# A change to a kernel

A Trainium2 kernel in raw Bass. Each change is traced through the code before it is run; then its result is given, and at the end why.

## The inputs

From the reference program:

~~~python
kernel_name = 'mk_decoder_postln_d4_seqx_r8_cb5e9e'
~~~

The reference program's inputs, by name, type and shape:

~~~text
x: float32 [32, 128, 128]
ctx_768: float32 [32, 77, 96]
mask_BxS_bf1: bool [32, 128]
mask_BxS2_bf1: bool [32, 77]
L0_attn_W_Q: float32 [32, 128, 32]
L0_attn_W_K: float32 [32, 128, 32]
L0_attn_W_V: float32 [256, 128, 1]
L0_attn_W_O: float32 [256, 1, 128]
L0_attn_b_Q: float32 [32, 32]
L0_attn_b_K: float32 [32, 32]
L0_attn_b_V: float32 [256, 1]
L0_attn_virtual_k: float32 [16, 32, 32]
L0_attn_virtual_v: float32 [16, 256, 1]
L0_xattn_Wq: float32 [128, 512]
L0_xattn_Wk: float32 [96, 512]
L0_xattn_Wv: float32 [96, 512]
L0_xattn_Wo: float32 [512, 128]
L0_xattn_bo: float32 [128]
L0_ffn_norm_scale: float32 [128]
L0_ffn_gate_w: float32 [128, 8]
L0_ffn_gate_b: float32 [8]
L0_ffn_mlp1_w: float32 [8, 128, 512]
L0_ffn_mlp1_b: float32 [8, 512]
L0_ffn_mlp2_w: float32 [8, 256, 128]
L0_ffn_mlp2_b: float32 [8, 128]
L1_attn_Wq: float32 [128, 128]
L1_attn_bq: float32 [128]
L1_attn_Wk: float32 [128, 128]
L1_attn_bk: float32 [128]
L1_attn_Wv: float32 [128, 128]
L1_attn_bv: float32 [128]
L1_attn_Wo: float32 [128, 128]
L1_attn_bo: float32 [128]
L1_xattn_w_q: float32 [128, 128]
L1_xattn_b_q: float32 [128]
L1_xattn_w_k: float32 [96, 128]
L1_xattn_b_k: float32 [128]
L1_xattn_w_v: float32 [96, 128]
L1_xattn_b_v: float32 [128]
L1_xattn_w_o: float32 [128, 128]
L1_xattn_b_o: float32 [128]
L1_ffn_router_w: float32 [128, 8]
L1_ffn_w1: float32 [8, 128, 128]
L1_ffn_w2: float32 [8, 128, 128]
L1_ffn_shared_gate_up: float32 [128, 256]
L1_ffn_shared_down: float32 [128, 128]
L1_ffn_shared_gate_w: float32 [128, 1]
L2_attn_Wq: float32 [128, 1024]
L2_attn_Wk: float32 [128, 1024]
L2_attn_Wv: float32 [128, 1024]
L2_attn_Wg: float32 [128, 1024]
L2_attn_bg: float32 [1024]
L2_attn_Wo: float32 [1024, 128]
L2_attn_ln1_w: float32 [128]
L2_attn_ln1_b: float32 [128]
L2_attn_ln2_w: float32 [128]
L2_attn_ln2_b: float32 [128]
L2_attn_W1: float32 [128, 512]
L2_attn_b1: float32 [512]
L2_attn_W2: float32 [512, 128]
L2_attn_b2: float32 [128]
L2_xattn_Wq: float32 [128, 128]
L2_xattn_Wk: float32 [96, 128]
L2_xattn_Wv: float32 [96, 128]
L2_xattn_W_film_in: float32 [128, 256]
L2_xattn_b_film_in: float32 [256]
L2_xattn_W_film_out: float32 [128, 256]
L2_xattn_b_film_out: float32 [256]
L2_xattn_g_norm_in: float32 [128]
L2_xattn_b_norm_in: float32 [128]
L2_xattn_g_norm_out: float32 [128]
L2_xattn_b_norm_out: float32 [128]
L2_xattn_g_ffn: float32 [128]
L2_xattn_b_ffn: float32 [128]
L2_xattn_W1: float32 [128, 512]
L2_xattn_b1: float32 [512]
L2_xattn_W2: float32 [512, 128]
L2_xattn_b2: float32 [128]
L2_xattn_log_dt: float32 [128]
L2_xattn_A_re: float32 [128, 64]
L2_xattn_A_im: float32 [128, 64]
L2_xattn_C_re: float32 [128, 64]
L2_xattn_C_im: float32 [128, 64]
L2_xattn_D_skip: float32 [128]
L2_xattn_mod_gate: float32 []
L2_ffn_Wg: float32 [128, 8]
L2_ffn_W1: float32 [8, 128, 512]
L2_ffn_b1: float32 [8, 512]
L2_ffn_W2: float32 [8, 512, 128]
L2_ffn_b2: float32 [8, 128]
L3_attn_Wq: float32 [128, 128]
L3_attn_bq: float32 [128]
L3_attn_Wk: float32 [128, 128]
L3_attn_bk: float32 [128]
L3_attn_Wv: float32 [128, 128]
L3_attn_bv: float32 [128]
L3_xattn_Wq: float32 [128, 128]
L3_xattn_bq: float32 [128]
L3_xattn_Wk: float32 [128, 96]
L3_xattn_bk: float32 [128]
L3_xattn_Wv: float32 [128, 96]
L3_xattn_bv: float32 [128]
L3_xattn_Wo: float32 [128, 128]
L3_xattn_bo: float32 [128]
L3_ffn_scale: float32 [128]
L3_ffn_centroids: float32 [8, 128]
L3_ffn_up_w: float32 [8, 128, 512]
L3_ffn_down_w: float32 [8, 256, 128]
~~~

## The kernel

This version passes the check below. Parts that the changes do not touch are left out, as marked.

~~~python
import math
from collections import namedtuple
from contextlib import ExitStack, contextmanager
import concourse.bass as bass
from concourse import mybir
ACT = mybir.ActivationFunctionType
ALU = mybir.AluOpType
AXX = mybir.AxisListType.X
F32 = mybir.dt.float32
U8 = mybir.dt.uint8
BF16 = mybir.dt.bfloat16
B_ALL = 32
P = 128
NB = 8
GB = 4
NG = NB // GB
GT = GB * P
L = 77
# ... lines 19 to 22 left out
def sublayer(nc, names):
    with ExitStack() as ctx:
        sems = {}
        nums = []
        for n in names.split():
            h = ctx.enter_context(nc.semaphore(f"{n}_{nc.next_id()}"))
            sems[n] = h
            nums.append(h.num)
        yield namedtuple("Semaphores", sems)(**sems), ctx
        nums.sort()
        first = prev = nums[0]
        for v in nums[1:] + [None]:
            if v is None or v != prev + 1:
                nc.gpsimd.sem_clear(range(first, prev + 1))
                first = v
            prev = v
        nc.all_engine_barrier()
def bc(ap, shape):
    return ap.broadcast_to(shape)
def pe_transpose4(nc, tiles, bank, ident):
    for j, t in enumerate(tiles):
        ins = nc.tensor.transpose(bank[:, j * P:(j + 1) * P], t, ident)
    return ins
def dve_ln_stats(nc, dve, E, s, k, src):
    st, mv = E.ln_stats[k % 8], E.ln_mv[k % 8]
    for b in range(GB):
        ins = nc.vector.bn_stats(st[:, b, :], src[:, b, :])
# ... lines 50 to 52 left out
        ins = nc.vector.bn_aggr(mv[:, b, :], st[:, b, :])
    ins.then_inc(s.ln_var, 1)
def dve_ln_apply(nc, dve, E, s, k, src, dst, scale=None, shift=None):
    mv, rstd = E.ln_mv[k % 8], E.ln_rstd[k % 8]
# ... lines 57 to 60 left out
        ins = nc.vector.tensor_scalar(dst[:, b, :], src[:, b, :], mv[:, b, 0:1], rstd[:, b:b + 1],
                                      ALU.subtract, ALU.mult)
# ... lines 63 to 65 left out
        ins = nc.vector.tensor_tensor(dst, dst, bc(scale.unsqueeze(1), [P, GB, P]), ALU.mult)
        ins.then_inc(s.ln_core, 1)
        dve.wait_ge(s.ln_core, 2 * k + 2)
        ins = nc.vector.tensor_tensor(dst, dst, bc(shift.unsqueeze(1), [P, GB, P]), ALU.add)
    return ins
def dve_layernorm(nc, dve, E, s, k, src, dst, scale=None, shift=None):
# ... lines 72 to 75 left out
def act_layernorm(nc, act, E, s, k):
    act.wait_ge(s.ln_var, k + 1)
    nc.scalar.activation(E.ln_std[k % 8][:], E.ln_mv[k % 8][:, :, 1], ACT.Sqrt,
                         bias=E.eps5[:]).then_inc(s.ln_std, 1)
def act_rstd(nc, act, E, s, k):
    act.wait_ge(s.ln_var, k + 1)
    nc.scalar.activation(E.ln_std[k % 8][:], E.ln_mv[k % 8][:, :, 1], ACT.Ln, bias=E.eps5[:]).then_inc(s.ln_std, 1)
    act.wait_ge(s.ln_std, k + 1)
    nc.scalar.activation(E.ln_rstd[k % 8][:], E.ln_std[k % 8][:], ACT.Exp, scale=-0.5).then_inc(s.ln_rstd, 1)
def dve_ln_scale(nc, dve, E, s, k, src, dst):
    mv, rstd = E.ln_mv[k % 8], E.ln_rstd[k % 8]
    dve.wait_ge(s.ln_rstd, k + 1)
    for b in range(GB):
        ins = nc.vector.tensor_scalar(dst[:, b, :], src[:, b, :], mv[:, b, 0:1], rstd[:, b:b + 1], ALU.subtract, ALU.mult)
    return ins
# ... lines 91 to 98 left out
LN = " ln_stats ln_var ln_std ln_rstd ln_core"
def grp(x, g):
    return x[:, g * GB:(g + 1) * GB, :]
def alloc_common(nc, ctx, E):
    def t(n, s, d=F32):
        return ctx.enter_context(nc.sbuf_tensor(n, s, d))
    E.x_all = t("x_res", [P, B_ALL, P]); E.ctx_all = t("ctx_T", [DC, B_ALL, L])
    E.vmask_all = t("vmask8", [P, B_ALL, L], U8); E.tmask_all = t("tmask8", [P, B_ALL], U8)
    E.act_warm = t("act_warm", [P, 1])
    E.ln_stats = [t(f"ln_stats{i}", [P, GB, 6]) for i in range(8)]
    E.ln_mv = [t(f"ln_mv{i}", [P, GB, 2]) for i in range(8)]
    E.ln_std = [t(f"ln_std{i}", [P, GB]) for i in range(8)]
    E.ln_rstd = [t(f"ln_rstd{i}", [P, GB]) for i in range(8)]
    E.ps = ctx.enter_context(nc.psum_tensor("banks", [P, 8, 512], F32))
    def scratch(c):
        return lambda n, s: c.enter_context(nc.sbuf_tensor(f"{n}_{nc.next_id()}", s, F32))
    E.scratch = scratch
def l0_attn(nc, E):
    W, PS = E.w, E.ps
    NB = B_ALL
    H, D, DV, VK = 32, 32, 8, 16
    K = P + VK
    BV = H * 32
    SHIFT = [p if p % 16 >= 8 else p + 8 for p in range(32)]
    NJ = H * D // P
    NR = H // 8
    N = NB * NR
    PB = 2
# ... lines 127 to 133 left out
    def due(n):
        return [(item, n // NPR + 1) for item in TAKE[n % NPR]] if n // NPR + 1 < NP else []
    with sublayer(nc, "cst vkc one xt_ps xt kq_ps raw flip0 flip1 cosm sinm rot v_ps v s_ps mx sub_a sub ex pt_ps pt z_ps shuf lnz rz zt o_ps res" + LN) as (s, ctx):
        sb = E.scratch(ctx)
# ... lines 138 to 140 left out
        VZ = sb("VZ", [P, 2, PB * BV + 16])
        SM = sb("SM", [P, 3, 9, P]); MX = sb("MX", [P, 2, 4, 2])
        PT = sb("PT", [P, 2, 9, P])
        RZ = sb("RZ", [P, 2, 2, P]); ZT = sb("ZT", [P, 4, 2, P])
# ... lines 145 to 168 left out
        def z_of(m):
            return PS[:, 6 + m % 2, 0:2 * P].rearrange("p (r q) -> p r q", r=2)
        def value_window(p, b, r, i, a):
            at = b * BV + 32 * (8 * r + 2 * i + a) + 16 * (1 - a)
            return VZ[:, p % 2, at:at + 32]
        def o_of(t):
            return PS[:, 0, 384:384 + P]
        with nc.Block() as block:
            @block.tensor
            def _(pe):
# ... lines 179 to 216 left out
                def weights_T(n, c):
                    item = f"T{c}"
# ... lines 219 to 249 left out
                for n in range(N + NR + 1):
# ... lines 251 to 256 left out
                    elif n % NR == 0:
                        pe.wait_ge(s.sub, N)
# ... lines 259 to 279 left out
            def _(act):
                nc.scalar.preload_act_table_set(EXP_LN)
                def take(item, p):
                    if item == "V":
                        return
                    bank = ring(item, p)
                    if item == "X":
                        act.wait_ge(s.xt_ps, p + 1)
                        if p >= 2:
                            act.wait_ge(s.kq_ps, 8 * (p - 1))
                            act.wait_ge(s.v_ps, p - 1)
                        nc.scalar.copy(XT[:, p % 2, :], bank[:, 0:PTOK]).then_inc(s.xt, 1)
                        return
                    r, a = int(item[1]), int(item[0] == "Q")
# ... lines 294 to 298 left out
                    bias = W.bq if a else W.bk
                    for jj in range(2):
                        ins = nc.scalar.activation(RAW[:, q % 2, a, jj, :], bank[:, jj * PTOK:(jj + 1) * PTOK], ACT.Identity,
                                                   bias=bias[:, 2 * r + jj:2 * r + jj + 1])
                    ins.then_inc(s.raw, 1)
                def invert(m):
                    act.wait_ge(s.shuf, m + 1)
                    nc.scalar.activation(RZ[:, m % 2], RZ[:, m % 2], ACT.Ln).then_inc(s.lnz, 1)
                    act.wait_ge(s.lnz, m + 1)
                    nc.scalar.activation(RZ[:, m % 2], RZ[:, m % 2], ACT.Exp, scale=-1.0).then_inc(s.rz, 1)
                def weights(k):
                    n, c = k // 3, k % 3
                    act.wait_ge(s.pt_ps, k + 1)
                    if c == 0 and n >= 2:
                        act.wait_ge(s.z_ps, n - 1)
                    nc.scalar.copy(PT[:, n % 2, 3 * c:3 * c + 3, :].rearrange("p h q -> p (h q)"), ring(f"T{c}", n)[:, 0:3 * P]).then_inc(s.pt, 1)
                for item in FIRST:
                    take(item, 0)
                for n in range(N + 8):
# ... lines 318 to 321 left out
                    if 1 <= n <= N:
                        act.wait_ge(s.sub, n)
                        nc.scalar.activation(SM[:, (n - 1) % 3], SM[:, (n - 1) % 3], ACT.Exp, scale=SCALE).then_inc(s.ex, 1)
                    if live:
                        weights(3 * (n - 2) + 2)
                    for item, p in due(n):
                        take(item, p)
                    if n >= 3 and n % 2 == 1 and (n - 3) // 2 < HALVES:
                        invert((n - 3) // 2)
                    if n >= GB * NR + 6 and (n - GB * NR - 6) % (GB * NR) == 0:
                        act_rstd(nc, act, E, s, (n - GB * NR - 6) // (GB * NR))
            @block.gpsimd
            def _(pool):
                for p in range(2):
                    nc.gpsimd.tensor_copy(KT[:, p, :, :, P:K], bc(W.vk.unsqueeze(2), [P, NJ, PB, VK])).then_inc(s.vkc, 1)
                nc.gpsimd.memset(VZ[:], 0.0).then_inc(s.one, 1)
                pool.wait_ge(s.one, 1)
                for p in range(2):
                    nc.gpsimd.memset(VZ[:, p, 0:PB * BV].rearrange("p (h e) -> p h e", e=32)[:, :, 24:32], 1.0).then_inc(s.one, 1)
                for q in range(NP * NR):
                    p, r = q // NR, q % NR
                    pool.wait_ge(s.raw, 2 * q + 2)
                    if p >= 2:
                        pool.wait_ge(s.s_ps, NPR * (p - 1))
# ... lines 346 to 355 left out
            def _(dve):
                nc.vector.tensor_copy(MASK[:], bc(E.causal.unsqueeze(1), [P, 2, K]))
                nc.vector.tensor_copy(IDB[:], E.ident).then_inc(s.cst, 1)
                def values(p):
                    dve.wait_ge(s.v_ps, p + 1)
                    if p == 0:
                        dve.wait_ge(s.one, 3)
                    if p >= 2:
                        dve.wait_ge(s.z_ps, NPR * (p - 1))
                    nc.vector.tensor_tensor(VZ[:, p % 2, 0:PB * BV].rearrange("p (b h e) -> p b h e", b=PB, e=32)[:, :, :, 16:24],
                                            ring("V", p).rearrange("p (b h d) -> p b h d", b=PB, d=DV),
                                            bc(W.bv.rearrange("p (h d) -> p h d", d=DV).unsqueeze(1), [P, PB, H, DV]), ALU.add).then_inc(s.v, 1)
                def turn(q):
                    dve.wait_ge(flips[q % 2], 128 * (q // 2 + 1))
                    f = FL[:, q % 2].rearrange("p a j (b q) -> p (a j b) q", b=PB)
                    nc.vector.tensor_tensor(f, f, bc(E.sin.unsqueeze(1), [P, 8, P]), ALU.mult).then_inc(s.sinm, 1)
                def residual(t):
                    if t >= NB:
                        return
                    dve.wait_ge(s.o_ps, t + 1)
                    nc.vector.tensor_tensor(E.x[:, t, :], o_of(t), E.x[:, t, :], ALU.add).then_inc(s.res, 1)
                def softmax_in(n):
                    sc = PS[:, 0:4, 0:2 * K].rearrange("p i (a k) -> p i a k", k=K)
                    dve.wait_ge(s.s_ps, n + 1)
# ... lines 380 to 385 stand in the diff
                    nc.vector.tensor_tensor(SM[:, n % 3, 0, :].rearrange("p (i a k) -> p i a k", i=4, a=2), sc[:, :, :, P:K],
                                            bc(MX[:, n % 2].unsqueeze(3), [P, 4, 2, VK]), ALU.subtract)
                    main = SM[:, n % 3, 1:9, :].rearrange("p (a i) k -> p i a k", a=2)
                    for h, done in ((0, s.sub_a), (2, s.sub)):
                        nc.vector.tensor_tensor(main[:, h:h + 2], sc[:, h:h + 2, :, 0:P], bc(MX[:, n % 2, h:h + 2].unsqueeze(3), [P, 2, 2, P]),
                                                ALU.subtract).then_inc(done, 1)
                def spread(m):
                    dve.wait_ge(s.z_ps, 2 * m + 2)
                    nc.vector.stream_shuffle(RZ[:, m % 2], z_of(m), SHIFT).then_inc(s.shuf, 1)
                def normalise(m):
                    dve.wait_ge(s.rz, m + 1)
                    if m >= 4:
                        dve.wait_ge(s.o_ps, m // 2 - 1)
                    nc.vector.tensor_tensor(ZT[:, m % 4], z_of(m), RZ[:, m % 2], ALU.mult).then_inc(s.zt, 1)
                values(0)
                for n in range(N + 8):
                    if n < NR:
                        turn(n)
                    if n < N:
                        softmax_in(n)
                    elif n % NR == 0:
                        residual(n // NR - 2)
                    if n >= 4 and n % 2 == 0 and (n - 4) // 2 < HALVES:
# ... lines 409 to 417 stand in the diff
                        turn(NR * (n // NPR) + 3)
                    if n >= GB * NR + 5 and (n - GB * NR - 5) % (GB * NR) == 0:
                        g = (n - GB * NR - 5) // (GB * NR)
                        dve.wait_ge(s.res, GB * (g + 1))
                        dve_ln_stats(nc, dve, E, s, g, grp(E.x, g))
                    if n >= GB * NR + 7 and (n - GB * NR - 7) % (GB * NR) == 0:
                        g = (n - GB * NR - 7) // (GB * NR)
                        dve_ln_scale(nc, dve, E, s, g, grp(E.x, g), grp(E.x, g))
def l0_xattn(nc, E, prefetch=()):
    W, PS = E.w, E.ps
    H, D = 8, 64
    NJ = H * D // P
# ... lines 430 to 433 left out
    with sublayer(nc, "xt_ps xt u_ps ua ud vz pz rb s_ps mx sub ex sm rz nm pt_ps pt zt_ps zt o_ps res w_ld" + LN) as (s, ctx):
        sb = E.scratch(ctx)
        QT = sb("QT", [P, NJ, NB * P]); KT = sb("KT", [P, NJ, NB, 2, L]); VA = sb("VA", [P, NB, H * D])
        MX = sb("MX", [P, 2, H]); SM = sb("SM", [P, 3, H, L]); SU = sb("SU", [P, 2, H]); RZ = sb("RZ", [P, 2, H])
        PT = sb("PT", [P, 2, H, P]); ZT = sb("ZT", [P, 2, NJ * P])
        XB = E.r
# ... lines 440 to 454 left out
        with nc.Block() as block:
            @block.sync
            def _(sp):
                for dst, src in prefetch:
                    sp.dma_start(dst, src).then_inc(s.w_ld, 16)
                if prefetch:
                    sp.wait_ge(s.w_ld, 16 * len(prefetch))
            @block.tensor
            def _(pe):
                for g in range(NG):
                    pe_transpose4(nc, [E.x[:, g * GB + b, :] for b in range(GB)], PS[:, 4 + g, :], E.ident).then_inc(s.xt_ps, 1)
# ... lines 466 to 479 left out
                def scores(t):
                    if t >= 2:
                        pe.wait_ge(s.sub, t - 1)
# ... lines 483 to 485 left out
                    ins.then_inc(s.s_ps, 1)
                def transposes(t):
                    pe.wait_ge(s.nm, t + 1)
                    for a in range(2):
                        k = 2 * t + a
                        if k >= 2:
                            pe.wait_ge(s.pt, k - 1)
                        for h in range(4):
                            ins = nc.tensor.transpose(PS[0:L, 4 + a, h * P:(h + 1) * P], SM[:, t % 3, 4 * a + h, :], E.ident)
                        ins.then_inc(s.pt_ps, 1)
                def mix(t):
                    if t >= 1:
                        pe.wait_ge(s.zt, t)
                    for a in range(2):
                        pe.wait_ge(s.pt, 2 * t + a + 1)
                        for h in range(4 * a, 4 * a + 4):
                            ins = nc.tensor.matmul(PS[h % 2 * D:(h % 2 + 1) * D, 6, h // 2 * P:(h // 2 + 1) * P], VA[:, t, h * D:(h + 1) * D],
                                                   PT[:, t % 2, h, :], start=True, stop=True)
                    ins.then_inc(s.zt_ps, 1)
                def project(t):
                    pe.wait_ge(s.zt, t + 1)
                    if t >= 1:
                        pe.wait_ge(s.res, t)
                    for j in range(NJ):
                        ins = nc.tensor.matmul(PS[:, 7, 0:P], ZT[:, t % 2, j * P:(j + 1) * P], W.wo[:, j, :], start=j == 0, stop=j == NJ - 1)
                    ins.then_inc(s.o_ps, 1)
# ... lines 512 to 521 left out
            def _(act):
                act_table(nc, E, ACT.Exp)
                for g in range(NG):
                    act.wait_ge(s.xt_ps, g + 1)
                    nc.scalar.copy(E.xt[:, g * GT:(g + 1) * GT], PS[:, 4 + g, :]).then_inc(s.xt, 1)
# ... lines 527 to 534 left out
                for i in range(NB + 2):
                    t = i - 2
                    if t >= 0:
                        for a in range(2):
                            act.wait_ge(s.pt_ps, 2 * t + a + 1)
                            if a == 0 and t >= 2:
                                act.wait_ge(s.zt_ps, t - 1)
                            nc.scalar.copy(PT[0:L, t % 2, 4 * a:4 * a + 4, :].rearrange("p h q -> p (h q)"), PS[0:L, 4 + a, :]).then_inc(s.pt, 1)
                    if i < NB:
                        act.wait_ge(s.sub, i + 1)
                        nc.scalar.activation(SM[:, i % 3], SM[:, i % 3], ACT.Exp, scale=float(D) ** -0.5).then_inc(s.ex, 1)
                    if i == NB - 1:
                        act_layernorm(nc, act, E, s, 0)
                    if t >= 0:
                        act.wait_ge(s.zt_ps, t + 1)
                        if t >= 2:
                            act.wait_ge(s.o_ps, t - 1)
# ... lines 552 to 605 left out
def moe(nc, E, kind, prefetch=(), store=None):
    W, PS = E.w, E.ps
    NB = B_ALL
    NG = NB // GB
# ... lines 610 to 616 left out
    S = 2 * NL
    units = [(e, 2 * gp + i) for gp in range(NPAIR) for e in range(NL) for i in range(2)]
    U = len(units)
    PB = 2 * GB
# ... lines 621 to 642 left out
    with sublayer(nc, "rm_stats rm_var rm_m2 rm_ms rm_std rm_rstd tn two xt_ps xt cn cn_ps cn_row lg_ps lg lgz m8 m8m rep sel sub ex "
                      "selx den rden wt wt_ps wtT_ps wtT b2_ps accb b1 "
                      "xo xo2 w_ld st h_ps act_done dve_h glu sig gl2 y_ps yw acc badd f_st rm_var2 f_var f_ln f_rs f_nm gate1 gate2 ws") as (s, ctx):
        sb = E.scratch(ctx)
# ... lines 647 to 679 left out
        with nc.Block() as block:
            @block.tensor
            def _(pe):
# ... lines 683 to 769 left out
                def bias(gp):
# ... lines 771 to 807 left out
            def _(act):
# ... lines 809 to 869 left out
                for u, (e, g) in enumerate(units):
                    if u >= 2 and kind in ("gelu", "silu"):
                        act.wait_ge(s.y_ps, u - 1)
                    if kind == "gelu":
                        for j in range(4):
                            act.wait_ge(s.h_ps, first[u] + j + 1)
                            ins = nc.scalar.activation(HT[:, u % 2, j, :], PS[:, (first[u] + j) % 4, :], ACT.Gelu,
                                                       bias=W.b1[:, e, j:j + 1]).then_inc(s.act_done, 1)
# ... lines 878 to 1181 left out
def l1_attn(nc, E):
    W, PS = E.w, E.ps
    H, D = 16, 8
    NG = B_ALL // GB
    KW = P + 1
    NW = P + H
    with sublayer(nc, "xt_ps xt q_ps k_ps v_ps mq rq kb mk eq ek qf kf v one kv_ps ks kvd n_ps den rz zn zt_ps zt o_ps rb res nb" + LN) as (s, ctx):
        sb = E.scratch(ctx)
        XT = sb("XT", [P, 2, GT]); EQ = sb("EQ", [P, 2, GT]); EK = sb("EK", [P, 2, GT]); KB = sb("KB", [P, 2, GT]); QF = sb("QF", [P, 2, GT]); KF = sb("KF", [P, 2, GT])
        V = sb("V", [P, 2, GB, KW]); KVD = sb("KVD", [P, 2, GB, NW]); KS = sb("KS", [P, 2, GB]); NB_Q = sb("NBQ", [P, 1])
# ... lines 1192 to 1196 left out
        with nc.Block() as block:
# ... lines 1198 to 1263 left out
            def _(act):
                nc.scalar.preload_act_table_set(EXP_LN)
                act.wait_ge(s.nb, 1)
                for i in range(-1, NG + 2):
                    g = i + 1
                    if g < NG:
                        act.wait_ge(s.xt_ps, g + 1)
                        if g >= 2:
                            act.wait_ge(s.v_ps, g - 1)
                        nc.scalar.copy(XT[:, g % 2, :], bank_xt).then_inc(s.xt, 1)
                    if 1 <= i <= NG:
                        t = i - 1
                        act.wait_ge(s.zt_ps, t + 1)
                        if t >= 2:
                            act.wait_ge(s.o_ps, t - 1)
                        nc.scalar.copy(ZT[:, t % 2].rearrange("p b q -> p (b q)"), bank_xt).then_inc(s.zt, 1)
                    if g < NG:
                        act.wait_ge(s.q_ps, g + 1)
                        if g >= 2:
                            act.wait_ge(s.qf, g - 1)
                        nc.scalar.activation(EQ[:, g % 2, :], bank_q, ACT.Relu, scale=-1.0, bias=NB_Q[:]).then_inc(s.mq, 1)
                        if g >= 2:
                            act.wait_ge(s.n_ps, g - 1)
                        nc.scalar.activation(QF[:, g % 2, :], bank_q, ACT.Relu, bias=W.bq).then_inc(s.rq, 1)
# ... lines 1288 to 1295 left out
                    if 2 <= i:
                        act_rstd(nc, act, E, s, i - 2)
            @block.gpsimd
            def _(pool):
                nc.gpsimd.memset(V[:, :, :, P:KW], 1.0).then_inc(s.one, 1)
                for g in range(NG):
                    pool.wait_ge(s.xt_ps, g + 1)
                    nc.gpsimd.tensor_tensor(grp(E.x, g), grp(E.x, g), bc(W.bo.unsqueeze(1), [P, GB, P]), ALU.add).then_inc(s.rb, 1)
            @block.vector
            def _(dve):
                def keys(g):
                    dve.wait_ge(s.k_ps, g + 1)
# ... lines 1308 to 1319 left out
                def values(g):
                    dve.wait_ge(s.v_ps, g + 1)
                    if g == 0:
                        dve.wait_ge(s.one, 1)
                    if g >= 2:
                        dve.wait_ge(s.kv_ps, g - 1)
                    nc.vector.tensor_tensor(V[:, g % 2, :, 0:P], bank_v.rearrange("p (b d) -> p b d", b=GB),
                                            bc(W.bv.unsqueeze(1), [P, GB, P]), ALU.add).then_inc(s.v, 1)
# ... lines 1328 to 1337 left out
                def normalise(g):
                    dve.wait_ge(s.n_ps, g + 1)
                    nc.vector.tensor_scalar(DEN[:, g % 2], nd[:, :, :, P:NW], 1e-6, None, ALU.add).then_inc(s.den, 1)
                    dve.wait_ge(s.den, g + 1)
                    nc.vector.reciprocal(RZ[:, g % 2], DEN[:, g % 2]).then_inc(s.rz, 1)
                    dve.wait_ge(s.rz, g + 1)
                    if g >= 2:
                        dve.wait_ge(s.zt_ps, g - 1)
                    for a in range(2):
                        ins = nc.vector.tensor_tensor(ZN[:, g % 2, 2 * a:2 * a + 2, :].rearrange("p b (h d) -> p b h d", d=D),
                                                      nd[:, a, :, 0:P].rearrange("p b (h d) -> p b h d", d=D),
                                                      bc(RZ[:, g % 2, a].unsqueeze(3), [P, 2, H, D]), ALU.mult)
                    ins.then_inc(s.zn, 1)
                def residual(g):
                    dve.wait_ge(s.o_ps, g + 1)
                    dve.wait_ge(s.rb, g + 1)
                    nc.vector.tensor_tensor(grp(E.x, g), bank_o.rearrange("p (b d) -> p b d", b=GB), grp(E.x, g), ALU.add).then_inc(s.res, 1)
                nc.vector.tensor_scalar(NB_Q[:], W.bq, -1.0, None, ALU.mult).then_inc(s.nb, 1)
                for i in range(-1, NG + 2):
                    if 0 <= i < NG:
                        mask(i)
                    if i + 1 < NG:
                        keys(i + 1)
                        values(i + 1)
# ... lines 1362 to 1364 left out
                    if 0 <= i < NG:
                        normalise(i)
                    if 1 <= i <= NG:
                        dve.wait_ge(s.res, i)
                        dve_ln_stats(nc, dve, E, s, i - 1, grp(E.x, i - 1))
                    if 2 <= i:
                        dve_ln_scale(nc, dve, E, s, i - 2, grp(E.x, i - 2), grp(E.x, i - 2))
def xattn16(nc, E, prefetch=()):
    W, PS = E.w, E.ps
    NB = B_ALL
    NG = NB // GB
    H, D = 16, 8
    CG = GB * L
# ... lines 1378 to 1390 stand in the diff
            if i >= 2:
                order += [("T", 4 * (i - 2) + a) for a in range(4)]
            if i // GB + 1 < NG:
                order.append(("XKVQ"[i % GB], i // GB + 1))
        place = {item: k for k, item in enumerate(order)}
        def bank_of(kind, n):
            return PS[:, 4 + place[kind, n] % 2, :]
        def bank_free(pe, kind, n):
            k = place[kind, n] - 2
            if k >= 0:
                before, m = order[k]
# ... lines 1402 to 1409 stand in the diff
            at = b * BV + 32 * h + PAD - D * (h % 4)
            return VZ[:, g % 2, at:at + 32]
        with nc.Block() as block:
            @block.tensor
            def _(pe):
                def unit(g, u):
                    kind = "XKVQ"[u]
                    bank = bank_of(kind, g)
                    bank_free(pe, kind, g)
                    if kind == "X":
                        pe_transpose4(nc, [E.x[:, g * GB + b, :] for b in range(GB)], bank, E.ident).then_inc(s.xt_ps, 1)
                    elif kind == "K":
                        nc.tensor.matmul(bank[:, 0:CG], W.wk, E.ctxT[:, g * GB:(g + 1) * GB, :].rearrange("c b l -> c (b l)"),
                                         start=True, stop=True).then_inc(s.k_ps, 1)
                    elif kind == "V":
                        for b in range(GB):
                            ins = nc.tensor.matmul(bank[0:L, b * P:(b + 1) * P], E.ctxT[:, g * GB + b, :], W.wv, start=True, stop=True)
                        ins.then_inc(s.v_ps, 1)
                    else:
                        pe.wait_ge(s.xt, g + 1)
                        nc.tensor.matmul(bank, W.wq, XT[:, g % 2, :], start=True, stop=True).then_inc(s.q_ps, 1)
                def scores(t):
                    g, b = t // GB, t % GB
                    if b == 0:
                        pe.wait_ge(s.q, g + 1)
                        pe.wait_ge(s.kd, g + 1)
                    if t >= 1:
                        pe.wait_ge(s.sub, t)
                    for c in range(4):
                        ins = nc.tensor.matmul(PS[:, c, 0:TAIL], QT[32 * c:32 * (c + 1), g % 2, b * P:(b + 1) * P],
                                               KD[32 * c:32 * (c + 1), g % 2, b].rearrange("p i l -> p (i l)"), start=True, stop=True)
                    ins.then_inc(s.s_ps, 1)
# ... lines 1442 to 1448 stand in the diff
                    ins.then_inc(s.pt_ps, 1)
                def mix(t, a):
                    g, b = t // GB, t % GB
                    pe.wait_ge(s.pt, 4 * t + a + 1)
                    if a == 0:
                        pe.wait_ge(s.one, 1)
# ... lines 1455 to 1466 stand in the diff
                    pe.wait_ge(s.zt, t + 1)
                    nc.tensor.matmul(o_of(t), ZT[:, t % 2, :], W.wo, start=True, stop=True).then_inc(s.o_ps, 1)
                for u in range(4):
                    unit(0, u)
                for i in range(NB + 3):
                    if i < NB:
                        scores(i)
                    t = i - 2
                    if 0 <= t < NB:
                        weights_T(t, 0)
                        weights_T(t, 1)
# ... lines 1478 to 1490 left out
            def _(act):
                nc.scalar.preload_act_table_set(EXP_LN)
                def unit(g, u):
                    bank = bank_of("XKVQ"[u], g)
                    if u == 0:
                        act.wait_ge(s.xt_ps, g + 1)
                        if g >= 2:
                            act.wait_ge(s.q_ps, g - 1)
                        nc.scalar.copy(XT[:, g % 2, :], bank).then_inc(s.xt, 1)
                    elif u == 1:
                        act.wait_ge(s.k_ps, g + 1)
                        if g >= 2:
                            act.wait_ge(s.kd, g - 1)
                        nc.scalar.activation(KT[:, g % 2].rearrange("p b l -> p (b l)"), bank[:, 0:CG], ACT.Identity, bias=W.bk).then_inc(s.k, 1)
                    elif u == 3:
                        act.wait_ge(s.q_ps, g + 1)
                        if g >= 2:
                            act.wait_ge(s.s_ps, GB * (g - 1))
# ... lines 1509 to 1515 stand in the diff
                            k = 4 * t + a
                            act.wait_ge(s.pt_ps, k + 1)
                            if a == 0 and t >= 2:
                                act.wait_ge(s.z_ps, t - 1)
                            nc.scalar.copy(PT[:, t % 2, a].rearrange("p c q -> p (c q)"), bank_of("T", k)[0:L, :]).then_inc(s.pt, 1)
                    if i // GB + 1 < NG:
                        unit(i // GB + 1, i % GB)
                    if i < NB:
# ... lines 1524 to 1538 stand in the diff
                    if g >= 2:
# ... lines 1540 to 1545 stand in the diff
                    sp.dma_start(dst, src).then_inc(s.w_ld, 16)
                if prefetch:
                    sp.wait_ge(s.w_ld, 16 * len(prefetch))
            @block.vector
            def _(dve):
                def values(g):
                    dve.wait_ge(s.v_ps, g + 1)
                    if g == 0:
                        dve.wait_ge(s.one, 1)
                    if g >= 2:
                        dve.wait_ge(s.z_ps, GB * (g - 1))
# ... lines 1557 to 1562 stand in the diff
                        t = i - 4
                        dve.wait_ge(s.o_ps, t + 1)
# ... lines 1565 to 1570 stand in the diff
                        nc.vector.tensor_reduce(MX[:, i % 2, :].rearrange("p (a h) -> p a h", a=4), sc, AXX, ALU.max).then_inc(s.mx, 1)
                        dve.wait_ge(s.mx, i + 1)
                        if i >= 3:
                            dve.wait_ge(s.pt_ps, 4 * (i - 2))
                        nc.vector.tensor_tensor(SM[:, i % 3].rearrange("p (a h) l -> p a h l", a=4), sc,
                                                bc(MX[:, i % 2, :].rearrange("p (a h) -> p a h", a=4).unsqueeze(3), [P, 4, 4, L]),
                                                ALU.subtract).then_inc(s.sub, 1)
                    if i >= 7 and (i - 7) % GB == 0:
                        g = (i - 7) // GB
                        dve.wait_ge(s.res, GB * (g + 1))
# ... lines 1581 to 1597 stand in the diff
    W, PS = E.w, E.ps
    NG = B_ALL // GB
    D, C, NJ = 64, 64, 8
    HD = 2 * NJ * D
    HALF = NJ * D
    CLIP = -math.log(1e6 - 1.0)
    ORDER = [("st", 0), ("ap", 0), ("X", 0)]
    for c in range(-2, B_ALL):
        for n, t in (("G", c + 2), ("QS", c), ("K1", c + 2), ("T1", c + 1), ("e", c + 2), ("K2", c + 2), ("T2", c + 1), ("l", c + 2), ("ES", c + 1),
                     ("ss", c + 2), ("O", c), ("r", c + 2), ("DF", c + 1), ("V", c + 2), ("n", c + 2), ("SC", c + 1), ("OUT", c), ("rt", c + 2)):
            if 0 <= t < B_ALL:
                ORDER.append((n, t))
# ... lines 1610 to 1614 left out
    with sublayer(nc, "pair st var lnv rs nm xn xt gb u eg lg lm sq1 sq2 c1 c2 ss1 ss2 ssm lss rn n1 n2 va exs kqd rt dece dec t1 t2 qdt at s1 "
                      "o1 ot res") as (s, ctx):
        sb = E.scratch(ctx)
        ST = sb("ST", [P, GB, 6]); MV = sb("MV", [P, GB, 2]); LV = sb("LV", [P, GB]); RS = sb("RS", [P, GB]); NM = sb("NM", [P, GB])
# ... lines 1619 to 1636 left out
        def freed(eng, n, t):
# ... lines 1638 to 1645 left out
            elif n == "V":
# ... lines 1647 to 1662 left out
            else:
                eng.wait_ge(s.res, t + 1)
        with nc.Block() as block:
            @block.tensor
            def _(pe):
                for k, (n, t) in enumerate(UNITS):
# ... lines 1669 to 1671 left out
                    if n in ("G", "K1", "K2", "V"):
# ... lines 1673 to 1688 left out
                    elif n == "V":
# ... lines 1690 to 1926 left out
def l2_tail(nc, E, A, M, u_dram, fo_dram):
    PS = E.ps
    NG = B_ALL // GB
    H, D, TOP = 4, 32, 32
# ... lines 1931 to 1945 left out
    with sublayer(nc, "st_a var_a ln_a rs_a nm_a xn st_o var_o ln_o rs_o nm_o ex_ st_i var_i ln_i rs_i nm_i xi "
                      "prep mb tm tx xt hid h_ps y_ps rx0 rx res te xe k_ps k v_ps v q_ps q s_ps sc m8 wk sub ex nx den rden wh aw a_ps at "
                      "c_ps ct f_ps fc fb u1 u2 aff su0 su1 sf0 sf1") as (s, ctx):
        sb = E.scratch(ctx)
# ... lines 1950 to 1987 left out
        with nc.Block() as block:
# ... lines 1989 to 2075 left out
            def _(act):
# ... lines 2077 to 2082 left out
                def apply(kind, g, dst, src, done):
                    c, _, _, _, _, nm = ln[kind]
# ... lines 2085 to 2158 left out
            def _(pool):
                def shift(kind, g):
                    c, _, _, _, rs, nm = ln[kind]
# ... lines 2162 to 2194 left out
            def _(dve):
                def stats(kind, g, src):
                    c, st, var, _, _, nm = ln[kind]
# ... lines 2198 to 2277 left out
def s4d_kernel(nc, E, k_dram, prefetch=()):
    W, PS = E.w, E.ps
    NA, NJ = 8, 16
# ... lines 2281 to 2283 left out
    with sublayer(nc, "dt dta ph0 ph kk kr r1 r2 rc er era si q1 q2 q3 q4 q5 q6 sin1 exp1 prod pq z m1 m2 g0 g k_ps ks0 ks1 zero k_st w_ld") as (s, ctx):
        sb = E.scratch(ctx)
# ... lines 2286 to 2291 left out
        KS = sb("KS", [NA, P, NJ]); ZERO = sb("ZERO", [P, P])
# ... lines 2293 to 2431 left out
    PS = E.ps
# ... lines 2433 to 2436 left out
        sb = E.scratch(ctx)
# ... lines 2438 to 2504 left out
    W, PS = E.w, E.ps
    NG = B_ALL // GB
# ... lines 2507 to 2515 left out
        sb = E.scratch(ctx)
# ... lines 2517 to 2680 left out
def l3_attn(nc, E):
    W, PS = E.w, E.ps
    NG = B_ALL // GB
    AW = P + 1
    with sublayer(nc, "xt_ps xt q_ps q k_ps k v_ps v one s_ps mx sub ex pt_ps pt z_ps rz res" + LN) as (s, ctx):
        sb = E.scratch(ctx)
        XT = sb("XT", [P, 2, GT]); QT = sb("QT", [P, 2, GT]); KT = sb("KT", [P, 2, GT]); VA = sb("VA", [P, 3, GB, AW])
        MX = sb("MX", [P, 2, GB]); SM = sb("SM", [P, 2, GB, P]); PT = sb("PT", [P, 2, GB, P]); RZ = sb("RZ", [P, 2, GB])
        bank_s, bank_x, bank_t, bank_q, bank_k, bank_v = [PS[:, n, :] for n in range(6)]
        zs = PS[:, 6:8, 0:2 * AW].rearrange("p a (b k) -> p a b k", b=2)
        with nc.Block() as block:
# ... lines 2692 to 2776 left out
            def _(dve):
                def values(g):
                    dve.wait_ge(s.v_ps, g + 1)
                    if g == 0:
                        dve.wait_ge(s.one, 1)
                    if g >= 3:
                        dve.wait_ge(s.z_ps, g - 2)
                    nc.vector.tensor_tensor(VA[:, g % 3, :, 0:P], bank_v.rearrange("p (b d) -> p b d", b=GB),
                                            bc(W.bv.unsqueeze(1), [P, GB, P]), ALU.add).then_inc(s.v, 1)
# ... lines 2786 to 2835 left out
        E = Environment()
        E.weights = {}
# ... lines 2838 to 2879 left out
        E.ident, E.ones_row, E.eps5, E.eps6, E.one = c["ident"], c["ones_row"], c["eps5"], c["eps6"], c["one"]
        E.ln2_20, E.headmask, E.flip, E.mask4 = c["ln2_20"], c["headmask"], c["flip"], c["mask4"]
        c, later = consts(top, "a_")
        E.blockmask = c["blockmask"]
        E.gla_sum, E.gla_after, E.gla_upto, E.gla_tril = c["gla_sum"], c["gla_after"], c["gla_upto"], c["gla_tril"]
# ... lines 2885 to 2930 left out
        E.r_all = region[:, RESID:RESID + B_ALL * P].rearrange("p (b d) -> p b d", b=B_ALL)
        run("l2_attn", gla)
        l2_tail(nc, E, E.weights["l2_attn"], E.weights["l2_mix"], u_dram, fo_dram)
        E.y_all = region[:, REGION - B_ALL * P:REGION].rearrange("p (b d) -> p b d", b=B_ALL)
# ... lines 2935 to 3047 left out
~~~

## The check

Each version is built for the chip and then run in the instruction-level simulator with its race detector on. The run must end, and the outputs must be finite and agree with the reference within bounds. A version can fail by a data race, a semaphore race, a deadlock, NaN or inf, wrong values, a read of memory that it has not written, or a refusal by the build. The simulator fills memory that was never written with NaN and refuses most reads of bytes that still belong to an earlier tile.

## Change 1, to the kernel above

~~~diff
--- before.py
+++ after.py
@@ -380,6 +380,9 @@
                     nc.vector.tensor_reduce(MX[:, n % 2], sc, AXX, ALU.max).then_inc(s.mx, 1)
                     if n >= 2 * NR and n % NR == 0:
                         residual(n // NR - 2)
+                    for item, p in due(n):
+                        if item == "V":
+                            values(p)
                     dve.wait_ge(s.mx, n + 1)
                     if n >= 3:
                         dve.wait_ge(s.pt_ps, 3 * (n - 2))
@@ -409,9 +412,6 @@
                         normalise((n - 4) // 2)
                     if n >= 3 and n % 2 == 1 and (n - 3) // 2 < HALVES:
                         spread((n - 3) // 2)
-                    for item, p in due(n):
-                        if item == "V":
-                            values(p)
                     if n // NPR + 1 < NP and n % NPR in (3, 5, 6):
                         turn(NR * (n // NPR + 1) + (3, 5, 6).index(n % NPR))
                     if n >= NPR and n // NPR < NP and n % NPR == 0:
@@ -1378,13 +1378,13 @@
     BV = H * 32
     PAD = 24
     TAIL = 4 * L
-    with sublayer(nc, "xt_ps xt k_ps k kd v_ps v one q_ps q s_ps mx sub ex pt_ps pt z_ps rz zt o_ps rb res w_ld" + LN) as (s, ctx):
+    with sublayer(nc, "xt_ps xt k_ps k kd v_ps v one q_ps q s_ps mx sub ex sm rz nm pt_ps pt z_ps zt o_ps rb res w_ld nm_" + LN) as (s, ctx):
         sb = E.scratch(ctx)
         XT = sb("XT", [P, 2, GT]); QT = sb("QT", [P, 2, GT]); KT = sb("KT", [P, 2, GB, L]); KD = sb("KD", [P, 2, GB, 4, L])
-        VZ = sb("VZ", [L, 2, GB * BV + 32]); OZ = sb("OZ", [L, 56])
-        MX = sb("MX", [P, 2, H]); SM = sb("SM", [P, 3, H, L]); PT = sb("PT", [L, 2, 4, 4, P])
-        ZERO = ctx.enter_context(nc.sbuf_tensor(f"zero_{nc.next_id()}", [1, 2 * P], BF16))
-        RZ = sb("RZ", [P, 2, P]); ZT = sb("ZT", [P, 2, P])
+        VZ = sb("VZ", [L, 2, GB * BV + 32]);
+        MX = sb("MX", [P, 2, H]); NM = sb("NM", [P, 2, GB]); SM = sb("SM", [P, 3, H, L]); PT = sb("PT", [L, 2, 4, 4, P])
+        ZERO = ctx.enter_context(nc.sbuf_tensor(f"zero_{nc.next_id()}", [1, P], BF16))
+        SU = sb("SU", [P, 2, H]); RZ = sb("RZ", [P, 2, H]); ZT = sb("ZT", [P, 2, P])
         XB = E.x
         order = [("X", 0), ("K", 0), ("V", 0), ("Q", 0)]
         for i in range(NB + 2):
@@ -1402,8 +1402,6 @@
                 pe.wait_ge({"T": s.pt, "X": s.xt, "K": s.k, "V": s.v, "Q": s.q}[before], m + 1)
         def z_of(t):
             return PS[:, 6 + t % 2, 0:P]
-        def sum_of(t):
-            return PS[:, 6 + t % 2, P:2 * P]
         def o_of(t):
             return PS[:, 6 + t % 2, 384:384 + P]
         def value_window(g, b, h):
@@ -1442,7 +1440,7 @@
                 def weights_T(t, a):
                     k = 4 * t + a
                     if a == 0:
-                        pe.wait_ge(s.ex, t + 1)
+                        pe.wait_ge(s.nm, t + 1)
                     bank_free(pe, "T", k)
                     for c in range(4):
                         ins = nc.tensor.transpose(bank_of("T", k)[0:L, c * P:(c + 1) * P], SM[:, t % 3, 4 * c + a, :], E.ident)
@@ -1455,12 +1453,9 @@
                         pe.wait_ge(s.v, g + 1)
                         if t >= 2:
                             pe.wait_ge(s.res, t - 1)
-                        nc.tensor.matmul(PS[:, 6 + t % 2, 0:2 * P], ZERO[:, 0:P], ZERO[:], start=True, stop=False)
+                        nc.tensor.matmul(z_of(t), ZERO[:], ZERO[:], start=True, stop=False)
                     for c in range(4):
-                        nc.tensor.matmul(z_of(t)[32 * c:32 * (c + 1)], value_window(g, b, 4 * c + a), PT[:, t % 2, a, c, :], start=False, stop=False)
-                    for c in range(4):
-                        ins = nc.tensor.matmul(sum_of(t)[32 * c:32 * (c + 1)], OZ[:, PAD - D * a:PAD - D * a + 32], PT[:, t % 2, a, c, :],
-                                               start=False, stop=a == 3)
+                        ins = nc.tensor.matmul(z_of(t)[32 * c:32 * (c + 1)], value_window(g, b, 4 * c + a), PT[:, t % 2, a, c, :], start=False, stop=a == 3)
                     if a == 3:
                         ins.then_inc(s.z_ps, 1)
                 def project(t):
@@ -1509,7 +1504,13 @@
                         nc.scalar.activation(QT[:, g % 2, :], bank, ACT.Identity, bias=W.bq).then_inc(s.q, 1)
                 for u in range(4):
                     unit(0, u)
-                for i in range(NB + 4):
+                for i in range(NB + 5):
+                    if 3 <= i < NB + 3:
+                        u = i - 3
+                        act.wait_ge(s.z_ps, u + 1)
+                        if u >= 2:
+                            act.wait_ge(s.o_ps, u - 1)
+                        nc.scalar.copy(ZT[:, u % 2, :], z_of(u)).then_inc(s.zt, 1)
                     t = i - 2
                     if 0 <= t < NB:
                         for a in range(4):
@@ -1524,15 +1525,22 @@
                         act.wait_ge(s.sub, i + 1)
                         nc.scalar.activation(SM[:, i % 3], SM[:, i % 3], ACT.Exp, scale=float(D) ** -0.5).then_inc(s.ex, 1)
                     if i >= 7 and (i - 7) % GB == 0:
-                        act_rstd(nc, act, E, s, (i - 7) // GB)
+                        g = (i - 7) // GB
+                        act_rstd(nc, act, E, s, g)
+                    if i >= 8 and (i - 8) % GB == 0:
+                        g = (i - 8) // GB
+                        act.wait_ge(s.nm_, 2 * g + 2)
+                        for b in range(GB):
+                            x = E.x[:, g * GB + b, :]
+                            nc.scalar.activation(x, x, ACT.Identity, bias=NM[:, g % 2, b:b + 1], scale=E.ln_rstd[g % 8][:, b:b + 1])
             @block.gpsimd
             def _(pool):
                 nc.gpsimd.memset(VZ[:], 0.0)
-                nc.gpsimd.memset(ZERO[:], 0.0)
-                nc.gpsimd.memset(OZ[:, 0:PAD], 0.0)
-                nc.gpsimd.memset(OZ[:, PAD + D:PAD + 32], 0.0)
-                nc.gpsimd.memset(OZ[:, PAD:PAD + D], 1.0).then_inc(s.one, 1)
-                for g in range(NG):
+                nc.gpsimd.memset(ZERO[:], 0.0).then_inc(s.one, 1)
+                def normalise(t):
+                    pool.wait_ge(s.rz, t + 1)
+                    nc.gpsimd.tensor_tensor(SM[:, t % 3], SM[:, t % 3], bc(RZ[:, t % 2, :].unsqueeze(2), [P, H, L]), ALU.mult).then_inc(s.nm, 1)
+                def group(g):
                     pool.wait_ge(s.xt_ps, g + 1)
                     nc.gpsimd.tensor_tensor(grp(XB, g), grp(XB, g), bc(W.bo.unsqueeze(1), [P, GB, P]), ALU.add).then_inc(s.rb, 1)
                     pool.wait_ge(s.k, g + 1)
@@ -1540,6 +1548,11 @@
                         pool.wait_ge(s.s_ps, GB * (g - 1))
                     nc.gpsimd.tensor_tensor(KD[:, g % 2], bc(KT[:, g % 2].unsqueeze(2), [P, GB, 4, L]),
                                             bc(E.mask4.unsqueeze(1).unsqueeze(3), [P, GB, 4, L]), ALU.mult).then_inc(s.kd, 1)
+                group(0)
+                for t in range(NB):
+                    normalise(t)
+                    if t % GB == 1 and t // GB + 1 < NG:
+                        group(t // GB + 1)
             @block.sync
             def _(sp):
                 for dst, src in prefetch:
@@ -1557,6 +1570,13 @@
                     nc.vector.tensor_tensor(VZ[:, g % 2, 0:GB * BV].rearrange("k (b h e) -> k b h e", b=GB, e=32)[:, :, :, PAD:PAD + D],
                                             bank_of("V", g)[0:L].rearrange("k (b h d) -> k b h d", b=GB, d=D),
                                             bc(W.bv[0:L].rearrange("k (h d) -> k h d", d=D).unsqueeze(1), [L, GB, H, D]), ALU.add).then_inc(s.v, 1)
+                def total(t):
+                    dve.wait_ge(s.ex, t + 1)
+                    nc.vector.tensor_reduce(SU[:, t % 2, :], SM[:, t % 3], AXX, ALU.add).then_inc(s.sm, 1)
+                    dve.wait_ge(s.sm, t + 1)
+                    if t >= 2:
+                        dve.wait_ge(s.nm, t - 1)
+                    nc.vector.reciprocal(RZ[:, t % 2, :], SU[:, t % 2, :]).then_inc(s.rz, 1)
                 values(0)
                 for i in range(NB + 5):
                     if 4 <= i < NB + 4:
@@ -1565,6 +1585,8 @@
                         if t % GB == 0:
                             dve.wait_ge(s.rb, t // GB + 1)
                         nc.vector.tensor_tensor(XB[:, t, :], o_of(t), XB[:, t, :], ALU.add).then_inc(s.res, 1)
+                    if 1 <= i <= NB:
+                        total(i - 1)
                     if i < NB:
                         sc = PS[:, 0:4, 0:TAIL].rearrange("p a (h l) -> p a h l", l=L)
                         dve.wait_ge(s.s_ps, i + 1)
@@ -1581,17 +1603,14 @@
                         dve_ln_stats(nc, dve, E, s, g, grp(XB, g))
                     if i < NB and i // GB + 1 < NG and i % GB == 2:
                         values(i // GB + 1)
-                    if 2 <= i < NB + 2:
-                        t = i - 2
-                        dve.wait_ge(s.z_ps, t + 1)
-                        nc.vector.reciprocal(RZ[:, t % 2, :], sum_of(t)).then_inc(s.rz, 1)
-                        dve.wait_ge(s.rz, t + 1)
-                        if t >= 2:
-                            dve.wait_ge(s.o_ps, t - 1)
-                        nc.vector.tensor_tensor(ZT[:, t % 2, :], z_of(t), RZ[:, t % 2, :], ALU.mult).then_inc(s.zt, 1)
                     if i >= 8 and (i - 8) % GB == 0:
                         g = (i - 8) // GB
-                        dve_ln_scale(nc, dve, E, s, g, grp(XB, g), grp(E.x, g))
+                        mv, rstd = E.ln_mv[g % 8], E.ln_rstd[g % 8]
+                        dve.wait_ge(s.ln_var, g + 1)
+                        nc.vector.tensor_scalar(NM[:, g % 2], mv[:, :, 0], -1.0, None, ALU.mult).then_inc(s.nm_, 1)
+                        dve.wait_ge(s.ln_rstd, g + 1)
+                        dve.wait_ge(s.nm_, 2 * g + 1)
+                        nc.vector.tensor_tensor(NM[:, g % 2], NM[:, g % 2], rstd[:], ALU.mult).then_inc(s.nm_, 1)
 def l1_xattn(nc, E, **kw): xattn16(nc, E, **kw)
 def l3_xattn(nc, E, **kw): xattn16(nc, E, **kw)
 def gla(nc, E):
~~~

### Trace

**1. Hunks in order.**
- l0_attn: `values(p)` moves from after `spread` to inside `softmax_in`, between the MX reduce and `dve.wait_ge(s.mx, n + 1)`. It touches VZ, a ring bank, s.v_ps, s.z_ps and s.v.
- xattn16 setup: semaphores sm, nm and nm_ are added. OZ goes, ZERO shrinks to [1, P], RZ becomes [P, 2, H], and SU and NM are new.
- `sum_of` (columns P:2P of banks 6 and 7) is removed.
- PE: `weights_T` waits s.nm instead of s.ex. The zeroing matmul covers z_of only, and the sum matmuls go.
- ACT: copies z_of to ZT at i = u+3, and applies the layernorm at i = 8+4g. Its loop now runs NB+5 trips.
- Pool: `normalise(t)` scales SM, and the group work is interleaved with it.
- DVE: `total(t)` is added, the old division is removed, and NM is built in place of dve_ln_scale.

**2. l0: does the moved values() wait on something behind its own sub?** The move places `dve.wait_ge(s.v_ps, p + 1)` and `s.z_ps >= NPR*(p-1)` before the increments s.sub_a and s.sub for n. With p = n//NPR+1 and r = n % NPR, the needed z covers units up to n-r-1. ACT trip n waits `s.sub, n`, which DVE trip n-1 supplied, and then copies the last third of unit n-2. Hence for r >= 1 every PT part of unit n-r-1 is reachable without sub n+1. For r = 0 unit n-1 would be needed, whose last copy follows `act.wait_ge(s.sub, n+1)`: that would be a cycle. The slot of V in TAKE is left out. The neighbours hint at it: the X take waits for kq and v of older pairs, the next pair's turns fall at r = 3, 5 and 6, and V needs X first. None of this proves the slot. PE's place for mix and for due items (259 to 279) is also left out, so this point stays open, with no printed line showing a cycle.

**3. l0: data.** `values` reads its ring bank after s.v_ps and writes VZ[p%2] after z_ps for the pair two back. Both waits travel with the call. The reduce before it writes MX, and the later `s.mx` wait still precedes the subtraction. PE is told by s.v as before. No memory access loses its order.

**4. xattn16: SM[t%3] through its life.** For t=0, DVE subtracts (sub=1), ACT exps (ex=1), and at DVE i=1 `total(0)` waits ex>=1 and reduces to SU[0] (sm=1). The reciprocal then writes RZ[0] (rz=1), Pool multiplies (nm=1), and PE transposes after `pe.wait_ge(s.nm, t + 1)`. At i=3 the subtraction rewrites slot 0 only after pt_ps>=4, which is all of unit 0's transposes. At t=31, total runs at i=32, allowed by `1 <= i <= NB`. The chain is complete.

**5. SU and RZ slots.** RZ[t%2] is rewritten after `s.nm >= t-1`, so Pool's unit t-2 has finished. SU[t%2] is overwritten by the reduce of t. The reciprocal of t-2 precedes it on the strict-FIFO Vector queue, and the wait sm>=t, on the later reduce of t-1, lies between them. The true read-after-write on SU has its own wait on sm.

**6. Shapes and arithmetic.** SM[:, t%3] is [128,16,77], SU is [128,16], and RZ broadcasts as [128,16,1] to [128,16,77]. Sum and scale use the same head order, so `4*c+a` in the transpose needs no matching change. Pool touches SBUF only. Weights are normalised before mixing, so a plain copy of z into ZT equals the former division.

**7. Banks 6 and 7.** ZERO[:] by ZERO[:] is [1,128] by [1,128] into [128,128] with start=True. The Trainium skill's PSUM page says that clears the bits of the whole bank over the written quadrants, and the four passes with start=False then add onto zeros. ZERO is written before s.one=1. VZ is cleared earlier on Pool, and each core handles its share in order before signalling the later memset. ACT reads z_of(u) after z_ps>=u+1. `project(u)` writes the same bank only after zt>=u+1, DVE reads o_of after o_ps, and mix(u+2) waits res>=u+1. So no two engines meet in the bank. ZT[u%2] is guarded by o_ps>=u-1.

**8. Does the new ACT wait at the top of a trip close a cycle?** ACT trip 5 waits z_ps>=3, unit 2. Unit 2's transposes need nm>=3, from DVE trip 3, and its PT copies are made in ACT trip 4. PE trip 4's scores need sub>=4, from DVE trip 3. Nothing needs ACT trip 5. DVE trip 6 waits o_ps>=3, which needs zt>=3 from ACT trip 5, already behind. mix(4) waits res>=3, from the start of DVE trip 6, whose project(2) needs no mix(4) under the printed loop length NB+3. Exact mix and project places are left out (1478 to 1490), but the copies that mix of u waits for come from ACT trip u+2.

**9. Pool interleaving.** After normalise(1) comes group(1), waiting k>=2 from ACT trip 1 and xt_ps>=2. normalise(2) follows. scores(4) needs kd>=2, available after DVE trip 2. For g=7, group follows normalise(25), long before scores(28). KD[g%2] waits s_ps>=4(g-1), the end of group g-2. The residual still waits rb.

**10. Layernorm tail.** For g=0, DVE at i=7 passes res>=4 and gives ln_var=1, and ACT at i=7 makes rstd. DVE at i=8 waits ln_var, writes -mean (nm_=1), waits ln_rstd and nm_>=1, and multiplies (nm_=2). ACT at i=8 waits nm_>=2 and computes x*rstd - mean*rstd, the correct form. For g=7 both reach i=36, the last trip of NB+5, with nm_=16. Only DVE increments nm_, each step being waited before the next. NM[g%2] is reused at DVE trip 16+4g. By then zt and ex have shown ACT past trip 8+4g: for g=7, zt=32 comes from ACT trip 34, after apply(5) at trip 28. Statistics read x before ACT overwrites it, ordered through nm_.

**11. Build matters.** No semaphore name repeats, and a trailing underscore is a legal field name. OZ and sum_of have no printed users left. RZ shrinks by 896 bytes per partition, more than SU and NM add. Scale and bias are [128,1] SBUF operands, a form the ScalarE page allows.

**12. Weighing.** The xattn16 rewrite closes everywhere the lines are printed. Its riskiest access is ACT's in-place write of E.x, closed by `act.wait_ge(s.nm_, 2 * g + 2)`. The remaining doubt is the l0 move, where a V slot at r=0 would hang. The printed lines do not show that, so the forecast is a pass, with deadlock the next most likely result.

Verdict before the run: it passes the check (chance of passing: 83 in 100).

### Result

The version passed the check.

## Why change 1 passed

A near version failed with a data race:

~~~text
RaceCondition: Single-core race (core 0)
READ(ln_mv7) without proper synchronization with prior op WRITE(ln_mv7) which is DVE instruction #2326, but this READ is only synchronized with DVE instructions through #2325.
Prior Instruction I-22137 : DVE BNStatsAggregate wait:S[ln_stats_19084]>=8 out=[dt.float32@ln_mv7_set:[[8, 128], [1, 2]]] in=[dt.float32@ln_stats7_set:[[24, 128], [1, 6]]] 
[cut]
~~~

From that version to this one:

~~~diff
--- before.py
+++ after.py
@@ -1607,4 +1607,5 @@
                         g = (i - 8) // GB
                         mv, rstd = E.ln_mv[g % 8], E.ln_rstd[g % 8]
+                        dve.wait_ge(s.ln_var, g + 1)
                         nc.vector.tensor_scalar(NM[:, g % 2], mv[:, :, 0], -1.0, None, ALU.mult).then_inc(s.nm_, 1)
                         dve.wait_ge(s.ln_rstd, g + 1)
~~~

The riskiest new read is in the layernorm tail of xattn16. `dve_ln_scale` waited `s.ln_rstd` before touching `mv`, and `act_rstd` waits `s.ln_var` first. The new `NM` product reads `mv[:, :, 0]` ahead of that wait, so it needs its own: `dve.wait_ge(s.ln_var, g + 1)`.

The near version lacks this line. Its message names the read of ln_mv7 against the BNStatsAggregate write on the same engine, synchronized only one instruction short. The code explains why group 7 is named. For g = 0 to 6 the tail runs at i = 8 to 32, and after the aggregate Vector waits on a later result of its own: `s.mx` in trips below 32, `s.sm` inside `total(31)` at i = 32. At i = 36 the residual, `total` and scores branches are all off, so nothing stands between the aggregate of i = 35 and the read.

The rule comes from the message and the Vector page of the Trainium skill: queue order and the DRAIN do not make a same-engine read-after-write safe. How stale the value would be on a chip is not run.

The trace in hindsight. The forecast was right. Step 10 lists the deciding wait ("DVE at i=8 waits ln_var") but never tests what its absence would do; step 12 ranks the in-place write of `E.x` as riskiest instead. Step 2 rested on the left-out contents of TAKE and step 8 on left-out PE calls; the pass settles both for the simulator: neither closes a cycle.

To carry over. When a change reads a same-engine result before a cross-engine wait that used to cover it, check for a wait on the producer, and test the last trip, where other branches and their waits are switched off.
